# A change to a kernel

A Trainium2 kernel in raw Bass. Each change is traced through the code before it is run; then its result is given, and at the end why.

## The inputs

From the reference program:

~~~python
kernel_name = 'mk_vit_tower_cls_d1_tok_img1024_r4_9eadd8'
~~~

The reference program's inputs, by name, type and shape:

~~~text
x: float32 [8, 256, 256, 1]
cls_tok: float32 [1, 1, 256]
L0_tok_Wa: float32 [1024, 1]
L0_tok_ba: float32 [1]
L0_tok_Wd1: float32 [3072, 3]
L0_tok_bd1: float32 [3]
L0_tok_Wd2: float32 [12288, 3]
L0_tok_bd2: float32 [3]
L0_tok_Wd3: float32 [49152, 3]
L0_tok_bd3: float32 [3]
L0_attn_W_qkv: float32 [4, 256, 3072]
L0_attn_W_r: float32 [4, 256, 1024]
L0_attn_W_o: float32 [4, 1024, 256]
L0_attn_u: float32 [16, 64]
L0_attn_v: float32 [16, 64]
L0_attn_ln1_g: float32 [4, 256]
L0_attn_ln1_b: float32 [4, 256]
L0_attn_W_ff1: float32 [4, 256, 1024]
L0_attn_b_ff1: float32 [4, 1024]
L0_attn_W_ff2: float32 [4, 1024, 256]
L0_attn_b_ff2: float32 [4, 256]
L0_attn_ln2_g: float32 [4, 256]
L0_attn_ln2_b: float32 [4, 256]
L0_ffn_macro_w: float32 [256, 4]
L0_ffn_micro_w: float32 [4, 256, 2]
L0_ffn_gate_w: float32 [8, 256, 512]
L0_ffn_up_w: float32 [8, 256, 512]
L0_ffn_down_w: float32 [8, 512, 256]
~~~

## The kernel

This version passes the check below. Parts that the changes do not touch are left out, as marked.

~~~python
from contextlib import ExitStack
import numpy as np
import concourse.bass as bass
# ... lines 4 to 9 stand in the diff
P = 128
B = 8
IMG = 256
D = IMG
KC = D // P
S = IMG + 1
CLS = IMG
L, H, DH, DF = 4, 16, 64, 1024
HD = H * DH
NP = HD // P
QT = 2
FC = DF // P
EPS = 1e-5
WS = 16.0
NT = B * QT + 1
# ... lines 25 to 30 stand in the diff
SPLIT = 256
G1, B1, G2, B2, BF2, BF1 = 0, 2, 4, 6, 8, 10
PAR_COLS = 18
BF1W = PAR_COLS
PAR_ALL = BF1W + FC
def const_arrays():
    pos = np.arange(S - 1, -1, -1, dtype=np.float32)
    freq = (np.float32(1.0) / np.power(np.float32(10000.0), np.arange(0, D, 2, dtype=np.float32) / np.float32(D))).astype(np.float32)
    ang = pos[:, None] * freq[None, :]
    r = np.concatenate([np.sin(ang), np.cos(ang)], axis=-1).astype(np.float32)
    r = np.concatenate([r[1:], r[:1]], axis=0)
    rT = np.ascontiguousarray(r.T.reshape(KC, P, S).transpose(1, 0, 2))
    p = np.arange(P)
    head = 2 * np.arange(NP)[None, :] + (p[:, None] >= DH)
    hmask = (head[:, :, None] == np.arange(H)[None, None, :]).astype(np.float32)
    sel = np.zeros((P, NP, P), np.float32)
# ... lines 47 to 57 stand in the diff
        bias = sb("gate_bias", [P, 10])
        scale = sb("gate_scale", [P, 10])
        half = sb("half", [P, 2, B, 8, 32])
        det = [sb("det1", [P, B, 3, 128]), sb("det2", [P, B, 3, 32]), sb("det3", [P, B, 3, 8])]
        app = [sb("app1", [P, B, 4, 32]), sb("app2", [P, B, 2, 16]), sb("app3", [P, B, 1, 8])]
        junk = sb("junk", [P, 384])
        part = sb("part", [P, B, 10])
        z = sb("z", [P, B, 10])
        top = sb("top", [P, B, 3])
# ... lines 67 to 70 left out
        xt = sb("xt", [P, NT, D])
        stats = sb("stats", [P, NT, 6])
        mv = sb("mv", [P, NT, 2])
        rstd = sb("rstd", [P, 3, NT])
# ... lines 75 to 77 left out
        cls_row = sb("cls_row", [B, D])
        bank = [ctx.enter_context(nc.psum_tensor(f"ta{i}", [P, 512], F32)) for i in range(8)]
        ident = keep["ident"]
        img_in, wd_in, small_in = sem("img_in"), sem("wd_in"), sem("small_in")
        dve = sem("dve_step")
        const_ok, part_ok, tot_ok, logit_ok, exp_ok, rec_ok = map(sem, (
            "const_ok", "part_ok", "tot_ok", "logit_ok", "exp_ok", "rec_ok"))
        h0_out, h0_in, var_ok, ln_ok, y0_ok, xn_ok = map(sem, (
            "h0_out", "h0_in", "var_ok", "ln_ok", "y0_ok", "xn_ok"))
        tr_ok, hi_ok, lo_ok, hd_out = map(sem, ("tr_ok", "hi_ok", "lo_ok", "hd_out"))
        w_in = [sem("w_in0"), sem("w_in1")]
# ... lines 89 to 94 stand in the diff
            sp.dma_start(img[:, :, :, :], io["x"]).then_inc(img_in, 16)
            for i, n in enumerate(("wd3", "wd2", "wd1")):
                sp.dma_start(wd[i][:, :, :], io[n]).then_inc(wd_in, 16)
            sp.dma_start(wa[:, :], io["wa"]).then_inc(wd_in, 16)
            sp.dma_start(bias[:, :], io["gate_bias"].partition_broadcast(P)).then_inc(wd_in, 16)
            sp.dma_start(ident[:, :], io["c_ident"]).then_inc(small_in, 16)
            sp.dma_start(cls_row[:, :], io["cls_tok"].partition_broadcast(B)).then_inc(small_in, 16)
            for i in range(NW):
                if i >= 2:
                    sp.wait_ge(w_lo, i - 1)
                sp.dma_start(wst[:, i % 2, :].rearrange("p (j c) -> p j c", c=SPLIT),
                             io["w"][0, i * CJ:(i + 1) * CJ].rearrange("j p c -> p j c")).then_inc(w_in[i % 2], 16)
            sp.wait_ge(small_in, 32)
            sp.dma_start(io["h0"][B * IMG:TOKENS, :], cls_row[:, :]).then_inc(h0_out, 16)
# ... lines 109 to 115 left out
            sp.dma_start(xt[:, 0:NT - 1, :], io["h0"][0:B * IMG, :].rearrange("(t p) d -> p t d", p=P)).then_inc(h0_in, 16)
            sp.dma_start(xt[0:B, NT - 1, :], io["h0"][B * IMG:TOKENS, :]).then_inc(h0_in, 16)
            sp.wait_ge(lo_ok, B + 1)
            sp.dma_start(io["hd"].rearrange("b p n -> p b n"), hs[:, :, :, :, :].rearrange("p b t k s -> p b (t k s)")).then_inc(hd_out, 16)
            sp.wait_ge(hd_out, 16)
        @block.gpsimd
        def _(pool):
            pool.memset(ones[:, :], 1.0).then_inc(const_ok, 1)
            for a, b_, v in ((0, 1, -0.125), (1, 4, 0.125), (4, 7, 0.25), (7, 10, 0.5)):
                pool.memset(scale[:, a:b_], v).then_inc(const_ok, 1)
            pool.memset(mv[:, :, :], 1.0).then_inc(const_ok, 1)
        @block.scalar
        def _(act):
            nc.scalar.preload_act_table_set("natural_log_exp_and_others")
            for i in range(NW):
                act.wait_ge(w_in[i % 2], 16 * (i // 2 + 1))
                if i * 2048 >= C_O:
                    act.wait_ge(w_centred, i - C_O // 2048 + 1)
                act.activation(keep["w"][:, 0, i * 2048:(i + 1) * 2048], wst[:, i % 2, :], ACT.Copy, scale=WS).then_inc(w_hi, 1)
            act.wait_ge(logit_ok, 1)
            act.activation(e[:, :, :], z[:, :, :], ACT.Exp).then_inc(exp_ok, 1)
            act.wait_ge(var_ok, 1)
            act.activation(rstd[:, 0, :], rstd[:, 2, :], ACT.Ln).then_inc(ln_ok, 1)
            act.wait_ge(ln_ok, 1)
            act.activation(rstd[:, 1, :], rstd[:, 0, :], ACT.Exp, scale=-0.5).then_inc(y0_ok, 1)
            for b in range(B + 1):
                act.wait_ge(tr_ok, b + 1)
                if b < B:
                    dst, src = hs[:, b, 0, :, 0:IMG], bank[b][:, :].rearrange("p (k s) -> p k s", k=KC)
                else:
                    dst, src = hs[:, :, 0, :, CLS].rearrange("p b k -> p k b"), bank[0][:, 0:KC * B].rearrange("p (k b) -> p k b", k=KC)
                act.activation(dst, src, ACT.Copy).then_inc(hi_ok, 1)
        @block.vector
        def _(v):
            n = [0]
            def step(ins, wait=True):
                ins.then_inc(dve, 1)
                n[0] += 1
                if wait:
                    v.wait_ge(dve, n[0])
            def centre_weights(i):
# ... lines 157 to 160 left out
                v.tensor_tensor(t, t, wmean[:, :].unsqueeze(2).broadcast_to([P, CJ, SPLIT]), ALU.add).then_inc(w_centred, 1)
            def split_weights(i):
# ... lines 163 to 166 left out
                v.scalar_tensor_tensor(keep["w"][:, 1, c], wst[:, i % 2, :], WS, keep["w"][:, 0, c],
                                       ALU.mult, ALU.subtract).then_inc(w_lo, 1)
# ... lines 169 to 191 left out
            v.sem_inc(part_ok, 1)
# ... lines 193 to 200 left out
            v.tensor_tensor(z3, z3, top[:, :, :].unsqueeze(3).broadcast_to([P, B, 3, 3]), ALU.subtract).then_inc(logit_ok, 1)
# ... lines 202 to 248 left out
        def _(pe):
            pe.wait_ge(const_ok, 6)
            pe.wait_ge(part_ok, 1)
            pe.matmul(bank[0][:, 0:B * 10], ones[:, :], part[:, :, :].rearrange("p b m -> p (b m)"), start=True, stop=True).then_inc(tot_ok, 1)
            pe.wait_ge(small_in, 32)
            pe.wait_ge(xn_ok, 1)
            for b in range(B):
                for k in range(KC):
                    for j in range(QT):
                        t = pe.transpose(bank[b][:, (k * QT + j) * P:(k * QT + j + 1) * P], xt[:, QT * b + j, k * P:(k + 1) * P], ident[:, :])
                t.then_inc(tr_ok, 1)
            pe.wait_ge(lo_ok, 1)
            for k in range(KC):
                t = pe.transpose(bank[0][:, k * B:(k + 1) * B], xt[0:B, NT - 1, k * P:(k + 1) * P], ident[0:B, 0:B])
            t.then_inc(tr_ok, 1)
def layer_norm_rows(v, step, x, out, stats, mv, rstd, var_ok, y0_ok):
    rows = lambda t: P if t < NT - 1 else B
    for t in range(NT):
        step(v.bn_stats(stats[0:rows(t), t, :], x[0:rows(t), t, :]), t == NT - 1)
    for t in range(NT):
        step(v.bn_aggr(mv[0:rows(t), t, :], stats[0:rows(t), t, :]), t == NT - 1)
    var, y, y2 = rstd[:, 2, :], rstd[:, 1, :], rstd[:, 0, :]
    step(v.tensor_scalar(var, mv[:, :, 1], EPS, None, ALU.add))
    v.sem_inc(var_ok, 1)
    v.wait_ge(y0_ok, 1)
    step(v.tensor_tensor(y2, y, y, ALU.mult))
    step(v.tensor_tensor(y2, y2, var, ALU.mult))
    step(v.tensor_scalar(y2, y2, -0.5, 1.5, ALU.mult, ALU.add))
    step(v.tensor_tensor(y, y, y2, ALU.mult))
    for t in range(NT):
        step(v.tensor_scalar(out[0:rows(t), t, :], x[0:rows(t), t, :], mv[0:rows(t), t, 0:1], rstd[0:rows(t), 1, t:t + 1],
                             ALU.subtract, ALU.mult), t == NT - 1)
class At:
    def __init__(self, eng, g):
        self.eng, self.g, self.kept = eng, g, {}
    def __call__(self, per, off):
        if isinstance(self.g, int):
            return per * self.g + off
        if per not in self.kept:
            self.kept[per] = self.eng.snap(self.g * per)
        return self.kept[per] + off if off else self.kept[per]
    def put(self, reg, per, off):
        value = self(per, off)
        if isinstance(value, int):
            return value
        self.eng.reg_mov(reg, value)
        return reg
    def prepare(self, *pers):
        for per in pers:
            self(per, 0)
# ... lines 299 to 305 left out
        self.first, self.last, self.last_layer = first, last, last_layer
# ... lines 307 to 328 left out
E_CHUNKS = E_COLS // SPLIT
# ... lines 330 to 343 left out
def attention_stage(nc, io, keep):
    with ExitStack() as ctx:
        sb = lambda n, s, d=F32: ctx.enter_context(nc.sbuf_tensor(n, s, d))
        sem = lambda n: ctx.enter_context(nc.semaphore(n))
        W, ident, hcls = keep["w"], keep["ident"], keep["hcls"]
# ... lines 349 to 352 left out
        hmask = sb("hmask", [P, NP, H])
# ... lines 354 to 372 left out
        nb = sb("nb", [P, QT * H])
# ... lines 374 to 380 left out
        hid = pt[:, 0:4, :, :, :].rearrange("p h t k s -> p (h t k s)").rearrange("p (t f s) -> p t f s", t=2, f=FC)
        pkr = sb("pkr", [P, 2, 2, S], F16)
        sel = sb("sel", [P, NP, P], F16)
# ... lines 384 to 397 left out
        bank = [ctx.enter_context(nc.psum_tensor(f"bk{i}", [P, 512], F32)) for i in range(8)]
# ... lines 399 to 404 left out
        cs_done, s_done, t_done, clst_done, key_done = map(sem, ("cs_done", "s_done", "t_done", "clst_done", "key_done"))
# ... lines 406 to 425 left out
        block = ctx.enter_context(nc.Block())
        TERMS = ((0, 0), (0, 1), (1, 0))
# ... lines 428 to 434 left out
        flat = lambda t: t[:, :, :, :].rearrange("p t k s -> p (t k s)")
        @block.sync
        def _(sp):
# ... lines 438 to 447 left out
            count = sp.alloc_register("sp_count")
            def hold(signal, n):
                if not isinstance(n, int):
                    sp.reg_mov(count, n)
                    n = count
                sp.wait_ge(const_ok, CONST)
                sp.wait_ge(signal, n)
# ... lines 455 to 459 left out
            def stack(at):
                hold(proj_lo, at(16, 16))
                hold(s_done, at(32, 0))
                for a in range(2):
                    rows = slice(64 * a, 64 * a + 64)
# ... lines 465 to 480 left out
            def body(at, l, b, kind):
                at.prepare(2, 4, 8, 16)
                n0 = chunks_before(at, l, kind)
                at1 = At(sp, at.g + 1)
# ... lines 485 to 537 left out
        def _(pool):
            count, count2 = pool.alloc_register("pool_count"), pool.alloc_register("pool_count2")
# ... lines 540 to 609 left out
            def body(at, l, b, kind):
                at1 = At(pool, at.g + 1)
# ... lines 612 to 630 left out
        def _(pe):
            mm = pe.matmul
            count = pe.alloc_register("pe_count")
# ... lines 634 to 645 left out
            def project_v(at, u):
                tt, half = divmod(u, 2)
                c0 = C_QKV + 2 * HD + half * 512
# ... lines 649 to 652 left out
            def class_v():
                for half in range(2):
                    c0 = C_QKV + 2 * HD + half * 512
# ... lines 656 to 687 left out
            first = At(pe, 0)
# ... lines 689 to 698 left out
            def body(at, l, b, kind):
                at1 = At(pe, at.g + 1)
# ... lines 701 to 828 left out
        def _(act):
# ... lines 830 to 865 left out
            first = At(act, 0)
# ... lines 867 to 881 left out
            def body(at, l, b, kind):
                at1, atl, atl1 = At(act, at.g + 1), At(act, l), At(act, l + 1)
                act.wait_ge(sc_ok, at(1, 1))
                act.activation(ec[:, :], ec[:, :], ACT.Exp, bias=nbc[:, 0:1], scale=-1.0, accum_out=sumc[:, 0:1]).then_inc(ec_ok, 1)
                for h in range(H):
                    for qt in range(QT):
                        act.wait_ge(s_ok, at(32, 2 * h + qt + 1))
                        act.activation(E[:, h % 2, qt, :], E[:, h % 2, qt, :], ACT.Exp, bias=nb[:, 2 * h + qt:2 * h + qt + 1],
                                       scale=-1.0, accum_out=sums[:, qt, h:h + 1]).then_inc(e_ok, 1)
# ... lines 891 to 953 left out
        def _(v):
            n = [0]
            count = v.alloc_register("dve_count")
# ... lines 957 to 992 left out
            def class_q(at):
                v.wait_ge(proj_lo, at(16, 16))
                for a in range(2):
                    rows = slice(DH * a, DH * a + DH)
# ... lines 997 to 1007 left out
            first = At(v, 0)
# ... lines 1009 to 1030 left out
            def body(at, l, b, kind):
                at1, atl, atl1 = At(v, at.g + 1), At(v, l), At(v, l + 1)
# ... lines 1033 to 1038 left out
                for h in range(H):
# ... lines 1040 to 1042 left out
                    for qt in range(QT):
# ... lines 1044 to 1046 left out
                        v.tensor_tensor_reduce(E[:, h % 2, qt, :], bank[qt][:, 0:S], cb[:, h, :], -SCORE, 3e38,
                                               ALU.add, ALU.min, nb[:, 2 * h + qt:2 * h + qt + 1]).then_inc(s_ok, 1)
# ... lines 1049 to 1056 left out
                    if h == 3:
                        v.wait_ge(pc_hi, at(1, 1))
                        v.tensor_tensor(pt[:, :, 1, :, CLS], bank[6][:, 0:QT * H].rearrange("p (k h) -> p h k", k=QT),
                                        pt[:, :, 0, :, CLS], ALU.subtract).then_inc(pc_lo, 1)
# ... lines 1061 to 1067 left out
                v.reciprocal(rs[:, :, :], sums[:, :, :]).then_inc(rs_ok, 1)
                v.wait_ge(ec_ok, at(1, 1))
                v.tensor_copy(ecr[:, 0, :], ec[:, CLS:S]).then_inc(rs_ok, 1)
                v.reciprocal(ecr[:, 1, :], sumc[:, :]).then_inc(rs_ok, 1)
                p_part(at, H - 1)
                v.wait_ge(key_hi, at(2, 2))
                v.tensor_tensor(pkr[0:H, 1, :, 0:IMG], bank[6][0:H, :].rearrange("p (t s) -> p t s", t=2),
                                pkr[0:H, 0, :, 0:IMG], ALU.subtract).then_inc(key_lo, 1)
                v.tensor_tensor(pkr[0:H, 1, :, CLS:S], ecr[:, :, :], pkr[0:H, 0, :, CLS:S], ALU.subtract).then_inc(key_lo, 1)
# ... lines 1077 to 1095 left out
                for m in range(KC):
# ... lines 1097 to 1099 left out
                    v.tensor_scalar(x[:, m, :], bank[4 + m][:, 0:S], 1.0 / WS, None, ALU.mult).then_inc(x1_ok, 1)
# ... lines 1101 to 1106 left out
                v.scalar_tensor_tensor(y[:, :], t1[:, :], 1.5, y[:, :], ALU.add, ALU.mult).then_inc(newton1, 1)
# ... lines 1108 to 1115 left out
                for k in range(KC):
                    v.wait_ge(z1_hi, at(2, k + 1))
                    v.scalar_tensor_tensor(hmid[:, 1, k, :], x[:, k, :], par[:, B1 + k:B1 + k + 1], hmid[:, 0, k, :],
                                           ALU.add, ALU.subtract).then_inc(z1_lo, 1)
# ... lines 1120 to 1127 left out
                def hidden_lo(j):
                    v.wait_ge(ff1_hi, at(8, j + 1))
                    if j % 2:
                        v.wait_ge(relu_ok, at(4, j // 2 + 1))
                        v.tensor_tensor(hid[:, 1, j, :], rel[:, 1, :], hid[:, 0, j, :], ALU.subtract).then_inc(ff1_lo, 1)
                    else:
                        v.wait_ge(rel_ok, at(4, j // 2 + 1))
                        v.scalar_tensor_tensor(hid[:, 1, j, :], rel[:, 0, :], 1.0 / WS, hid[:, 0, j, :],
                                               ALU.mult, ALU.subtract).then_inc(ff1_lo, 1)
                for j in range(0, FC, 2):
                    v.wait_ge(ff1_hi, at(8, j + 1))
                    v.wait_ge(ff1_lo, at(8, max(j - 1, 0)))
                    v.tensor_scalar(rel[:, 0, :], bank[FB[j % 3]][:, 0:S], par[:, BF1W + j:BF1W + j + 1], 0.0, ALU.add, ALU.max).then_inc(rel_ok, 1)
# ... lines 1141 to 1145 left out
                for m in range(KC):
                    if m == KC - 1:
                        sum_squares(sq2_ok, at(2, 2), sum2_ok)
                    v.wait_ge(sq2_ok, at(2, m + 1))
                    v.tensor_scalar(x[:, m, :], bank[4 + m][:, 0:S], 1.0 / WS, par[:, BF2 + m:BF2 + m + 1], ALU.mult, ALU.add).then_inc(x2_ok, 1)
            iterations(v, body)
            variance_y(y2_ok, L * B, 7, vy_ok)
def expert_stage(nc, io, keep):
    with ExitStack() as ctx:
        sb = lambda n, s, d=F32: ctx.enter_context(nc.sbuf_tensor(n, s, d))
# ... lines 1156 to 1164 stand in the diff
        rstd = sb("rstd2", [P, 3, NT])
        rw = sb("rw", [P, KC, E_G + E_N])
        rw2 = sb("rw2", [P, 2, KC, E_G + E_N], F16)
        s_ = sb("route_s", [P, NT, E_G + E_N])
# ... lines 1169 to 1227 stand in the diff
            act.wait_ge(var_ok, 1)
            act.activation(rstd[:, 0, :], rstd[:, 2, :], ACT.Ln).then_inc(ln_ok, 1)
            act.wait_ge(ln_ok, 1)
            act.activation(rstd[:, 1, :], rstd[:, 0, :], ACT.Exp, scale=-0.5).then_inc(y0_ok, 1)
            for b in range(B + 1):
                act.wait_ge(tr_done, b + 1)
# ... lines 1234 to 1259 stand in the diff
            def step(ins, wait=True):
                ins.then_inc(dve, 1)
                n[0] += 1
# ... lines 1263 to 1272 stand in the diff
                if b < B:
                    r = y[:, QT * b:QT * b + QT, :]
                    src = bank[b][:, :].rearrange("p (j d) -> p j d", j=QT)
                else:
# ... lines 1277 to 1284 stand in the diff
                src, dst = images(b)
                v.tensor_tensor(dst(1), src, dst(0), ALU.subtract).then_inc(xt_lo, 1)
            v.wait_ge(rexp_ok, 2)
# ... lines 1288 to 1341 stand in the diff
            pe.wait_ge(identh_ok, 1)
            pe.wait_ge(ha_in, 16)
            for b in range(B + 1):
                if b == B:
                    pe.wait_ge(h1_ok, 1)
                for j in range(QT if b < B else 1):
                    for k in range(KC):
                        for t in range(2):
                            lhs = ha[:, b, t, k, j * P:(j + 1) * P] if b < B else ha[:, :, t, k, CLS]
                            out = bank[b % B][0:P if b < B else B, j * D + k * P:j * D + (k + 1) * P]
# ... lines 1352 to 1354 left out
            for b in range(B):
                for k in range(KC):
                    for j in range(QT):
                        r = pe.transpose(bank[b][:, (k * QT + j) * P:(k * QT + j + 1) * P], xn[:, QT * b + j, k * P:(k + 1) * P], ident[:, :])
                r.then_inc(tr_done, 1)
            pe.wait_ge(xt_lo, 1)
            for k in range(KC):
                r = pe.transpose(bank[0][:, k * B:(k + 1) * B], xn[0:B, NT - 1, k * P:(k + 1) * P], ident[0:B, 0:B])
            r.then_inc(tr_done, 1)
            pe.wait_ge(xt_lo, B + 1)
            n = E_G + E_N
            for t in range(NT):
# ... lines 1367 to 1410 stand in the diff
        sb = lambda n, s, d=F32: ctx.enter_context(nc.sbuf_tensor(n, s, d))
        keep = {"ident": sb("ident", [P, P])}
        with ExitStack() as inner:
            keep["w"] = inner.enter_context(nc.sbuf_tensor("w_sb", [P, 2, W_COLS], F16))
            keep["hcls"] = inner.enter_context(nc.sbuf_tensor("hcls", [P, 2, KC, B], F16))
            token_stage(nc, io, keep)
            attention_stage(nc, io, keep)
        expert_stage(nc, io, keep)
def laid_out(i):
    g = lambda n: np.asarray(i[n])
# ... lines 1421 to 1447 left out
    io = {n[3:-5]: nc.dram_tensor(n, a.shape, mybir.dt.from_np(a.dtype), kind="ExternalInput").ap() for n, a in arrays.items()}
# ... lines 1449 to 1451 left out
~~~

## The check

Each version is built for the chip and then run in the instruction-level simulator with its race detector on. The run must end, and the outputs must be finite and agree with the reference within bounds. A version can fail by a data race, a semaphore race, a deadlock, NaN or inf, wrong values, a read of memory that it has not written, or a refusal by the build. The simulator fills memory that was never written with NaN and refuses most reads of bytes that still belong to an earlier tile.

## Change 1, to the kernel above

~~~diff
--- before.py
+++ after.py
@@ -4,6 +4,7 @@
 from concourse import mybir
 F32 = mybir.dt.float32
 F16 = mybir.dt.float16
+I32 = mybir.dt.int32
 ALU = mybir.AluOpType
 ACT = mybir.ActivationFunctionType
 AX = mybir.AxisListType
@@ -25,6 +26,8 @@
 E_N, E_F, E_G, E_K = 8, 512, 4, 2
 EFC = E_F // P
 TOKENS = B * S
+SLOT_TILES = (TOKENS + E_G * (P - 1)) // P
+ROW = D + E_K
 C_QKV, C_R, C_1, C_O, C_2 = 0, 6144, 8192, 10240, 12288
 W_COLS = 14336
 E_COLS = 3072
@@ -47,11 +50,17 @@
     for c in range(NP):
         for m in range(P):
             sel[2 * c + (m >= DH), c, m] = 1.0
-    return {"c_rT": rT, "c_hmask": hmask, "c_sel": sel, "c_ident": np.eye(P, dtype=np.float32)}
+    upper = (p[:, None] < p[None, :]).astype(np.float32)
+    steps = np.concatenate([P * np.arange(NT), np.arange(SLOT_TILES)]).astype(np.float32)
+    row_on = (p[:, None] < B).astype(np.float32)
+    return {"c_upper": upper, "c_steps": steps, "c_row_on": row_on, "c_rT": rT, "c_hmask": hmask, "c_sel": sel, "c_ident": np.eye(P, dtype=np.float32)}
 def token_stage(nc, io, keep):
     with ExitStack() as ctx:
         sb = lambda n, s, d=F32: ctx.enter_context(nc.sbuf_tensor(n, s, d))
-        sem = lambda n: ctx.enter_context(nc.semaphore(n))
+        used = []
+        def sem(n):
+            used.append(ctx.enter_context(nc.semaphore(n)))
+            return used[-1]
         img = sb("img", [P, B, 8, 64])
         wd = [sb("wd_l1", [P, 384, 3]), sb("wd_l2", [P, 96, 3]), sb("wd_l3", [P, 24, 3])]
         wa = sb("wa", [P, 8])
@@ -89,6 +98,7 @@
         w_hi, w_lo, w_centred = map(sem, ("w_hi", "w_lo", "w_centred"))
         NW = W_COLS // 2048
         CJ = 2048 // SPLIT
+        ctx.callback(clear, nc, used)
         block = ctx.enter_context(nc.Block())
         @block.sync
         def _(sp):
@@ -1156,9 +1166,15 @@
         sem = lambda n: ctx.enter_context(nc.semaphore(n))
         ident = keep["ident"]
         ident_h = sb("ident_h", [P, P], F16)
+        upper = sb("upper", [P, P])
+        upper_h = sb("upper_h", [P, P], F16)
+        ones_h = sb("ones_h", [P, P], F16)
+        steps = sb("steps", [P, NT + SLOT_TILES])
+        row_on = sb("row_on", [P, 1])
         ha = sb("ha", [P, B, 2, KC, S], F16)
         y = sb("y_rows", [P, NT, D])
-        xn = sb("xn_rows", [P, NT, D])
+        xn = sb("xn_rows", [P, NT, ROW])
+        back = xn
         xT = sb("xT_cols", [P, 2, KC, TOKENS], F16)
         stats = sb("stats2", [P, NT, 6])
         mv = sb("mv2", [P, NT, 2])
@@ -1169,59 +1185,117 @@
         top = sb("route_top", [P, NT, 1])
         val = sb("route_val", [P, NT, 1])
         eq = sb("route_eq", [P, NT, E_G])
+        eq_h = sb("route_eq_h", [P, NT, E_G], F16)
         rem = sb("route_rem", [P, NT, 1])
         pair_sum = sb("route_pair", [P, NT, E_G])
-        wgt = sb("route_w", [P, E_N, NT])
-        we = sb("we_sb", [P, 2, E_CHUNKS, 2, SPLIT], F16)
-        gs = sb("gate_silu", [P, 2, 512])
-        hf = sb("hidden_f", [P, 2, 512])
-        hd = sb("hidden", [P, 2, 2, EFC, 512], F16)
-        hc = sb("hidden_cls", [P, 2, EFC, B], F16)
+        share = sb("route_share", [P, NT, E_G, E_K])
+        total = sb("slot_total", [P, NT, E_G])
+        upto = sb("slot_upto", [P, 2, NT, E_G])
+        cmp = sb("slot_cmp", [P, E_G, SLOT_TILES])
+        tiles_n = sb("slot_tiles", [P, E_G])
+        end = sb("slot_end", [P, E_G])
+        base = sb("slot_base", [P, E_G])
+        place = sb("slot_place", [P, NT, E_G])
+        slot_f = sb("slot_f", [P, NT])
+        slot = sb("slot", [P, NT], I32)
+        group_f = sb("group_f", [P, SLOT_TILES])
+        group = sb("group", [P, SLOT_TILES], I32)
+        zero = sb("zero_row", [P, ROW])
+        we = sb("we_sb", [P, E_N, E_CHUNKS, 2, SPLIT], F16)
+        xs = sb("xs", [P, 2, ROW])
+        xt = sb("xt_slots", [P, 2, 2, KC, P], F16)
+        ys = sb("ys", [P, 2, D])
+        gs = sb("gate_silu", [P, E_K, E_F])
+        hf = sb("hidden_f", [P, E_K, E_F])
+        hid = sb("hidden", [P, E_K, 2, E_F], F16)
         bank = [ctx.enter_context(nc.psum_tensor(f"ex{i}", [P, 512], F32)) for i in range(8)]
-        ha_in, h0_in, rw_in = map(sem, ("ha_in", "h0_in3", "rw_in"))
-        we_in = [sem("we_in0"), sem("we_in1")]
+        ha_in, h0_in, rw_in, we_in, zeros_in = map(sem, ("ha_in", "h0_in3", "rw_in", "we_in", "zeros_in"))
+        scattered, out_done = map(sem, ("scattered", "out_done"))
+        gathered_by = [sem(f"gathered{i}") for i in range(4)]
+        xs_in, ys_out = [sem("xs_in0"), sem("xs_in1")], [sem("ys_out0"), sem("ys_out1")]
         zero_ok, identh_ok, res_done, h1_ok, var_ok, y0_ok, ln_ok, xn_ok = map(sem, (
             "zero_ok", "identh_ok", "res_done", "h1_ok", "var_ok3", "y0_ok3", "ln_ok3", "xn_ok3"))
-        tr_done, xt_hi, xt_lo, route_done, rexp_ok, route_ok, dve = map(sem, (
-            "tr_done", "xt_hi", "xt_lo", "route_done", "rexp_ok", "route_ok", "dve_step3"))
-        gu_done, silu_ok, hf_ok, h_hi, h_lo, dn_done, acc_ok, out_done = map(sem, (
-            "gu_done", "silu_ok", "hf_ok", "h_hi", "h_lo", "dn_done", "acc_ok", "out_done"))
+        tr_done, xt_hi, xt_lo, route_done, rexp_ok, dve = map(sem, (
+            "tr_done", "xt_hi", "xt_lo", "route_done", "rexp_ok", "dve_step3"))
+        eq_ok, rank_done, slot_ok, weights_ok = map(sem, ("eq_ok", "rank_done", "slot_ok", "weights_ok"))
+        x_done, x_hi, x_lo, down_done, y_ok, added = map(sem, ("x_done", "x_hi", "x_lo", "down_done", "y_ok", "added"))
+        per_expert = lambda n: [sem(f"{n}{k}") for k in range(E_K)]
+        gu_done, silu_ok, h_ok, t_done, hid_hi, hid_lo = map(per_expert, ("gu_done", "silu_ok", "h_ok", "ht_done", "hid_hi", "hid_lo"))
         TERMS = ((0, 0), (0, 1), (1, 0))
-        GATE, UP, DOWN = 0, 1024, 2048
-        BLOCKS = [(i * 512, 512) for i in range(4)] + [(B * IMG, B)]
-        PER = len(BLOCKS) * EFC
+        GATE, UP, DOWN = 0, 1024 // SPLIT, 2048 // SPLIT
+        ZEROS = 4
+        FCH = E_F // SPLIT
         cols = lambda t: slice(t * P, (t + 1) * P) if t < NT - 1 else slice(B * IMG, TOKENS)
         rows = lambda t: P if t < NT - 1 else B
-        ORDER = (("h", 0), ("h", 1), ("d", 0), ("h", 2), ("d", 1), ("h", 3), ("h", 4), ("d", 2), ("d", 3), ("d", 4))
-        tiles = lambda n: range(4 * n, 4 * n + 4) if n < 4 else (NT - 1,)
         block = ctx.enter_context(nc.Block())
         def images(b):
             if b < B:
                 return bank[b][:, :].rearrange("p (k s) -> p k s", k=KC), (lambda t: xT[:, t, :, b * IMG:(b + 1) * IMG])
             return bank[0][:, 0:KC * B].rearrange("p (k b) -> p k b", k=KC), (lambda t: xT[:, t, :, B * IMG:TOKENS])
-        def hidden(nb, t, f):
-            return hd[:, nb % 2, t, f, :] if nb < 4 else hc[:, t, f, :]
+        def slot_tiles(eng, tile):
+            with eng.Fori(0, SLOT_TILES // 2 - 1) as i:
+                for parity in range(2):
+                    tile(At(eng, eng.snap(i * 2 + parity)), parity, False)
+            for parity in range(2):
+                tile(At(eng, SLOT_TILES - 2 + parity), parity, parity == 1)
         @block.sync
         def _(sp):
+            count = sp.alloc_register("sp_count3")
             sp.dma_start(ha[:, :, :, :, :].rearrange("p b t k s -> p b (t k s)"), io["hd"].rearrange("b p n -> p b n")).then_inc(ha_in, 16)
             sp.dma_start(y[:, 0:NT - 1, :], io["h0"][0:B * IMG, :].rearrange("(t p) d -> p t d", p=P)).then_inc(h0_in, 16)
             sp.dma_start(y[0:B, NT - 1, :], io["h0"][B * IMG:TOKENS, :]).then_inc(h0_in, 16)
             sp.dma_start(rw[:, :, :], io["rw"]).then_inc(rw_in, 16)
+            sp.dma_start(upper[:, :], io["c_upper"]).then_inc(rw_in, 16)
+            sp.dma_start(steps[:, :], io["c_steps"].partition_broadcast(P)).then_inc(rw_in, 16)
+            sp.dma_start(row_on[:, :], io["c_row_on"]).then_inc(rw_in, 16)
+            sp.wait_ge(zero_ok, ZEROS)
+            sp.dma_start(io["xs"].rearrange("(j p) c -> p j c", p=P), zero[:, :].unsqueeze(1).broadcast_to([P, SLOT_TILES, ROW])).then_inc(zeros_in, 16)
             for e in range(E_N):
-                if e >= 2:
-                    sp.wait_ge(dn_done, NT * (e - 1))
-                sp.dma_start(we[:, e % 2, :, :, :].rearrange("p j t c -> p j (t c)"),
-                             io["we_split"][e * E_CHUNKS:(e + 1) * E_CHUNKS].rearrange("j p t c -> p j (t c)")).then_inc(we_in[e % 2], 16)
+                sp.dma_start(we[:, e, :, :, :].rearrange("p j t c -> p j (t c)"),
+                             io["we_split"][e * E_CHUNKS:(e + 1) * E_CHUNKS].rearrange("j p t c -> p j (t c)")).then_inc(we_in, 16)
+            def hold(signal, n):
+                if not isinstance(n, int):
+                    sp.reg_mov(count, n)
+                    n = count
+                sp.wait_ge(zero_ok, ZEROS)
+                sp.wait_ge(signal, n)
+            def load(j, parity):
+                sp.dma_start(xs[:, parity, :], io["xs"][bass.ds(j * P, P), :]).then_inc(xs_in[parity], 16)
+            def tile(at, parity, last):
+                hold(y_ok, at(1, 1))
+                sp.dma_start(io["ys"][bass.ds(at(P, 0), P), :], ys[:, parity, :]).then_inc(ys_out[parity], 16)
+                if not isinstance(at.g, int):
+                    hold(x_done, at(1, 1))
+                    hold(h_ok[1], at(1, 1))
+                    load(at(1, 2), parity)
+            sp.wait_ge(scattered, 16 * NT)
+            for j in range(2):
+                load(j, j)
+            slot_tiles(sp, tile)
             for b in range(B):
-                sp.wait_ge(acc_ok, NT * (E_N - 1) + QT * (b + 1))
+                sp.wait_ge(added, QT * (b + 1))
                 sp.dma_start(io["out"][b, 1:S, :].rearrange("(j p) d -> p j d", p=P), y[:, QT * b:QT * b + QT, :]).then_inc(out_done, 16)
-            sp.wait_ge(acc_ok, NT * E_N)
+            sp.wait_ge(added, NT)
             sp.dma_start(io["out"][:, 0, :], y[0:B, NT - 1, :]).then_inc(out_done, 16)
             sp.wait_ge(out_done, 16 * (B + 1))
         @block.gpsimd
         def _(pool):
             pool.memset(mv[:, :, :], 1.0).then_inc(zero_ok, 1)
             pool.memset(s_[:, :, :], 0.0).then_inc(zero_ok, 1)
+            pool.memset(zero[:, :], 0.0).then_inc(zero_ok, 1)
+            pool.memset(ones_h[:, :], 1.0).then_inc(zero_ok, 1)
+            pool.wait_ge(zeros_in, 16)
+            pool.wait_ge(slot_ok, 1)
+            pool.wait_ge(weights_ok, 1)
+            for t in range(NT):
+                r = rows(t)
+                pool.indirect_dma_start(io["xs"], bass.IndirectOffsetOnAxis(slot[0:r, t:t + 1], 0), xn[0:r, t, :], None).then_inc(scattered, 16)
+            pool.wait_ge(scattered, 16 * NT)
+            for i in range(2):
+                pool.wait_ge(ys_out[i], 16 * SLOT_TILES // 2)
+            for t in range(NT):
+                r = rows(t)
+                pool.indirect_dma_start(back[0:r, t, 0:D], None, io["ys"], bass.IndirectOffsetOnAxis(slot[0:r, t:t + 1], 0)).then_inc(gathered_by[t % 4], 16)
         @block.scalar
         def _(act):
             nc.scalar.preload_act_table_set("natural_log_exp_and_others")
@@ -1234,26 +1308,33 @@
                 src, dst = images(b)
                 act.activation(dst(0), src, ACT.Copy).then_inc(xt_hi, 1)
             act.wait_ge(route_done, 1)
-            act.wait_ge(zero_ok, 2)
+            act.wait_ge(zero_ok, ZEROS)
             n = E_G + E_N
             act.activation(s_[:, 0:NT - 1, :], bank[1][:, 0:(NT - 1) * n].rearrange("p (t n) -> p t n", n=n), ACT.Exp, scale=-1.0 / WS).then_inc(rexp_ok, 1)
             act.activation(s_[0:B, NT - 1, :], bank[1][0:B, (NT - 1) * n:NT * n], ACT.Exp, scale=-1.0 / WS).then_inc(rexp_ok, 1)
             nc.scalar.preload_act_table(ACT.Silu)
-            def expert(at):
-                i = 0
-                for kind, nb in ORDER:
-                    if kind == "d":
-                        continue
-                    w = BLOCKS[nb][1]
-                    for f in range(EFC):
-                        act.wait_ge(gu_done, at(PER, i + 1))
-                        act.activation(gs[:, f % 2, 0:w], bank[f % 2][:, 0:w], ACT.Silu, scale=1.0 / WS).then_inc(silu_ok, 1)
-                        act.wait_ge(hf_ok, at(PER, i + 1))
-                        act.activation(hidden(nb, 0, f), hf[:, f % 2, 0:w], ACT.Copy).then_inc(h_hi, 1)
-                        i += 1
-            with act.Fori(0, E_N // 2) as ep:
-                for eo in range(2):
-                    expert(At(act, act.snap(ep * 2 + eo)))
+            def rows_hi(at, parity):
+                act.wait_ge(x_done, at(1, 1))
+                act.activation(xt[:, parity, 0, :, :].rearrange("p k s -> p (k s)"), bank[7][:, 0:D], ACT.Copy).then_inc(x_hi, 1)
+            def silu(at, k):
+                act.wait_ge(gu_done[k], at(1, 1))
+                act.wait_ge(h_ok[k], at(1, 0))
+                act.activation(gs[:, k, :], bank[2 * k][:, :], ACT.Silu, scale=1.0 / WS).then_inc(silu_ok[k], 1)
+            def hidden_hi(at, k):
+                act.wait_ge(t_done[k], at(1, 1))
+                act.activation(hid[:, k, 0, :], bank[4 + k][:, :], ACT.Copy).then_inc(hid_hi[k], 1)
+            def tile(at, parity, last):
+                at1 = At(act, at.g + 1)
+                if not last:
+                    rows_hi(at1, 1 - parity)
+                silu(at, 1)
+                hidden_hi(at, 0)
+                if not last:
+                    silu(at1, 0)
+                hidden_hi(at, 1)
+            rows_hi(At(act, 0), 0)
+            silu(At(act, 0), 0)
+            slot_tiles(act, tile)
         @block.vector
         def _(v):
             n = [0]
@@ -1263,10 +1344,11 @@
                 if wait:
                     v.wait_ge(dve, n[0])
             v.tensor_copy(ident_h[:, :], ident[:, :]).then_inc(identh_ok, 1)
-            v.wait_ge(rw_in, 16)
+            v.wait_ge(rw_in, 16 * 4)
             step(v.tensor_scalar(rw[:, :, :], rw[:, :, :], WS, None, ALU.mult))
             step(v.tensor_copy(rw2[:, 0, :, :], rw[:, :, :]))
             step(v.tensor_tensor(rw2[:, 1, :, :], rw[:, :, :], rw2[:, 0, :, :], ALU.subtract))
+            step(v.tensor_copy(upper_h[:, :], upper[:, :]))
             v.wait_ge(h0_in, 32)
             for b in range(B + 1):
                 v.wait_ge(res_done, b + 1)
@@ -1277,8 +1359,8 @@
                     r, src = y[0:B, NT - 1, :], bank[0][0:B, 0:D]
                 v.tensor_tensor(r, src, r, ALU.add).then_inc(h1_ok, 1)
             v.wait_ge(h1_ok, B + 1)
-            v.wait_ge(zero_ok, 2)
-            layer_norm_rows(v, step, y, xn, stats, mv, rstd, var_ok, y0_ok)
+            v.wait_ge(zero_ok, ZEROS)
+            layer_norm_rows(v, step, y, xn[:, :, 0:D], stats, mv, rstd, var_ok, y0_ok)
             v.sem_inc(xn_ok, 1)
             for b in range(B + 1):
                 v.wait_ge(xt_hi, b + 1)
@@ -1288,54 +1370,92 @@
             step(v.tensor_scalar(s_[:, :, :], s_[:, :, :], 1.0, None, ALU.add))
             step(v.reciprocal(s_[:, :, :], s_[:, :, :]))
             g, m = s_[:, :, 0:E_G], s_[:, :, E_G:].rearrange("p t (g e) -> p t g e", e=E_K)
-            step(v.tensor_reduce(top[:, :, :], g, AX.X, ALU.max))
-            step(v.tensor_tensor(eq[:, :, :], g, top[:, :, :].broadcast_to([P, NT, E_G]), ALU.is_equal), False)
-            step(v.tensor_scalar(val[:, :, :], top[:, :, :], 1e-9, None, ALU.add))
-            step(v.reciprocal(val[:, :, :], val[:, :, :]), False)
+            step(v.tensor_reduce(top[:, :, :], g, AX.X, ALU.max), False)
             step(v.memset(rem[:, :, :], 1.0))
-            step(v.tensor_tensor(val[:, :, :], val[:, :, :], top[:, :, :], ALU.mult))
-            step(v.tensor_scalar(val[:, :, :], val[:, :, :], 1.0 / WS, None, ALU.mult))
+            step(v.tensor_tensor(eq[:, :, :], g, top[:, :, :].broadcast_to([P, NT, E_G]), ALU.is_equal))
             for i in range(E_G):
                 step(v.tensor_tensor(eq[:, :, i:i + 1], eq[:, :, i:i + 1], rem[:, :, :], ALU.mult))
                 step(v.tensor_tensor(rem[:, :, :], rem[:, :, :], eq[:, :, i:i + 1], ALU.subtract))
+            step(v.tensor_scalar(eq[:, NT - 1, :], eq[:, NT - 1, :], row_on[:, 0:1], None, ALU.mult))
+            v.tensor_copy(eq_h[:, :, :], eq[:, :, :]).then_inc(eq_ok, 1)
+            v.wait_ge(rank_done, 1)
+            tg = lambda bk: bank[bk][:, 0:NT * E_G].rearrange("p (t g) -> p t g", g=E_G)
+            step(v.tensor_copy(total[:, :, :], tg(3)), False)
+            step(v.tensor_copy(upto[:, 0, :, :], tg(3)))
+            now, reach = 0, 1
+            while reach < NT:
+                a, b_ = upto[:, now, :, :], upto[:, 1 - now, :, :]
+                step(v.tensor_copy(b_[:, 0:reach, :], a[:, 0:reach, :]), False)
+                step(v.tensor_tensor(b_[:, reach:NT, :], a[:, reach:NT, :], a[:, 0:NT - reach, :], ALU.add))
+                now, reach = 1 - now, 2 * reach
+            upto_n = upto[:, now, :, :]
+            step(v.tensor_tensor(cmp[:, :, 0:NT], upto_n[:, NT - 1, :].unsqueeze(2).broadcast_to([P, E_G, NT]),
+                                 steps[:, 0:NT].unsqueeze(1).broadcast_to([P, E_G, NT]), ALU.is_gt))
+            step(v.tensor_reduce(tiles_n[:, :], cmp[:, :, 0:NT], AX.X, ALU.add))
+            step(v.tensor_copy(end[:, 0:1], tiles_n[:, 0:1]))
+            for i in range(1, E_G):
+                step(v.tensor_tensor(end[:, i:i + 1], end[:, i - 1:i], tiles_n[:, i:i + 1], ALU.add))
+            step(v.tensor_tensor(base[:, :], end[:, :], tiles_n[:, :], ALU.subtract))
+            step(v.tensor_scalar(base[:, :], base[:, :], float(P), None, ALU.mult))
+            step(v.tensor_tensor(place[:, :, :], tg(2), upto_n, ALU.add))
+            step(v.tensor_tensor(place[:, :, :], place[:, :, :], total[:, :, :], ALU.subtract))
+            step(v.tensor_tensor(place[:, :, :], place[:, :, :], base[:, :].unsqueeze(1).broadcast_to([P, NT, E_G]), ALU.add))
+            step(v.tensor_tensor(place[:, :, :], place[:, :, :], eq[:, :, :], ALU.mult))
+            step(v.tensor_reduce(slot_f[:, :], place[:, :, :], AX.X, ALU.add))
+            step(v.tensor_copy(slot[:, :], slot_f[:, :]))
+            step(v.tensor_tensor(cmp[:, 0:E_G - 1, :], steps[:, NT:].unsqueeze(1).broadcast_to([P, E_G - 1, SLOT_TILES]),
+                                 end[:, 0:E_G - 1].unsqueeze(2).broadcast_to([P, E_G - 1, SLOT_TILES]), ALU.is_ge))
+            step(v.tensor_reduce(group_f[:, :], cmp[:, 0:E_G - 1, :].rearrange("p g j -> p j g"), AX.X, ALU.add))
+            step(v.tensor_copy(group[:, :], group_f[:, :]))
+            v.sem_inc(slot_ok, 1)
+            step(v.tensor_scalar(val[:, :, :], top[:, :, :], 1e-9, None, ALU.add))
+            step(v.reciprocal(val[:, :, :], val[:, :, :]))
+            step(v.tensor_tensor(val[:, :, :], val[:, :, :], top[:, :, :], ALU.mult))
             step(v.tensor_tensor(eq[:, :, :], eq[:, :, :], val[:, :, :].broadcast_to([P, NT, E_G]), ALU.mult))
             step(v.tensor_reduce(pair_sum[:, :, :], m, AX.X, ALU.add))
             step(v.tensor_scalar(pair_sum[:, :, :], pair_sum[:, :, :], 1e-9, None, ALU.add))
             step(v.reciprocal(pair_sum[:, :, :], pair_sum[:, :, :]))
             step(v.tensor_tensor(eq[:, :, :], eq[:, :, :], pair_sum[:, :, :], ALU.mult))
             for i in range(E_K):
-                out = wgt[:, :, :].rearrange("p (g e) t -> p e t g", e=E_K)[:, i]
-                step(v.tensor_tensor(out, m[:, :, :, i], eq[:, :, :], ALU.mult))
-            v.sem_inc(route_ok, 1)
-            def expert(at, e):
-                v.wait_ge(acc_ok, at(NT, 0))
-                i = j = 0
-                for kind, nb in ORDER:
-                    if kind == "h":
-                        w = BLOCKS[nb][1]
-                        if nb < 2:
-                            v.wait_ge(dn_done, at(NT, 0))
-                        elif nb < 4:
-                            v.wait_ge(dn_done, at(NT, 4 * (nb - 1)))
-                        for f in range(EFC):
-                            v.wait_ge(silu_ok, at(PER, i + 1))
-                            v.wait_ge(h_lo, at(PER, max(i - 1, 0)))
-                            v.scalar_tensor_tensor(hf[:, f % 2, 0:w], bank[2 + f % 2][:, 0:w], 1.0 / WS, gs[:, f % 2, 0:w],
-                                                   ALU.mult, ALU.mult).then_inc(hf_ok, 1)
-                            v.wait_ge(h_hi, at(PER, i + 1))
-                            v.tensor_tensor(hidden(nb, 1, f), hf[:, f % 2, 0:w], hidden(nb, 0, f), ALU.subtract).then_inc(h_lo, 1)
-                            i += 1
-                    else:
-                        for t in tiles(nb):
-                            v.wait_ge(dn_done, at(NT, j + 1))
-                            r = rows(t)
-                            v.scalar_tensor_tensor(y[0:r, t, :], bank[4 + j % 4][0:r, 0:D], wgt[0:r, e, t:t + 1], y[0:r, t, :],
-                                                   ALU.mult, ALU.add).then_inc(acc_ok, 1)
-                            j += 1
-            with v.Fori(0, E_N // 2) as ep:
-                for eo in range(2):
-                    e = v.snap(ep * 2 + eo)
-                    expert(At(v, e), e)
+                step(v.tensor_tensor(share[:, :, :, i], m[:, :, :, i], eq[:, :, :], ALU.mult))
+            for i in range(E_K):
+                step(v.tensor_reduce(xn[:, :, D + i], share[:, :, :, i], AX.X, ALU.add))
+            v.sem_inc(weights_ok, 1)
+            def rows_lo(at, parity):
+                v.wait_ge(x_hi, at(1, 1))
+                v.tensor_tensor(xt[:, parity, 1, :, :].rearrange("p k s -> p (k s)"), bank[7][:, 0:D],
+                                xt[:, parity, 0, :, :].rearrange("p k s -> p (k s)"), ALU.subtract).then_inc(x_lo, 1)
+            def hidden(at, parity, k):
+                v.wait_ge(silu_ok[k], at(1, 1))
+                v.wait_ge(t_done[k], at(1, 0))
+                v.scalar_tensor_tensor(hf[:, k, :], bank[2 * k + 1][:, :], xs[:, parity, D + k:D + k + 1], gs[:, k, :],
+                                       ALU.mult, ALU.mult).then_inc(h_ok[k], 1)
+            def hidden_lo(at, k):
+                v.wait_ge(hid_hi[k], at(1, 1))
+                v.tensor_tensor(hid[:, k, 1, :], bank[4 + k][:, :], hid[:, k, 0, :], ALU.subtract).then_inc(hid_lo[k], 1)
+            def tile(at, parity, last):
+                at1 = At(v, at.g + 1)
+                if not last:
+                    rows_lo(at1, 1 - parity)
+                hidden(at, parity, 1)
+                hidden_lo(at, 0)
+                if not last:
+                    hidden(at1, 1 - parity, 0)
+                hidden_lo(at, 1)
+                if isinstance(at.g, int):
+                    stored = 16 * (at.g // 2)
+                else:
+                    stored = at(8, -8 * parity)
+                v.wait_ge(ys_out[parity], stored)
+                v.wait_ge(down_done, at(1, 1))
+                v.tensor_scalar(ys[:, parity, :], bank[6][:, 0:D], 1.0 / (WS * WS), None, ALU.mult).then_inc(y_ok, 1)
+            rows_lo(At(v, 0), 0)
+            hidden(At(v, 0), 0, 0)
+            slot_tiles(v, tile)
+            for t in range(NT):
+                r = rows(t)
+                v.wait_ge(gathered_by[t % 4], 16 * (t // 4 + 1))
+                v.tensor_tensor(y[0:r, t, :], y[0:r, t, :], back[0:r, t, 0:D], ALU.add).then_inc(added, 1)
         @block.tensor
         def _(pe):
             mm = pe.matmul
@@ -1367,44 +1487,77 @@
                 for i, (k, a, m) in enumerate((k, a, m) for k in range(KC) for a in range(2) for m in range(2)):
                     r = mm(bank[1][0:rows(t), t * n:(t + 1) * n], xT[:, m, k, cols(t)], rw2[:, a, k, :], start=i == 0, stop=i == 7)
             r.then_inc(route_done, 1)
-            pe.wait_ge(rexp_ok, 2)
-            pe.wait_ge(route_ok, 1)
-            def expert(at, eo, loads):
-                pe.wait_ge(we_in[eo], loads)
-                i = j = 0
-                for kind, nb in ORDER:
-                    if kind == "h":
-                        c0, w = BLOCKS[nb]
-                        for f in range(EFC):
-                            pe.wait_ge(hf_ok, at(PER, max(i - 1, 0)))
-                            for base, bk in ((GATE, f % 2), (UP, 2 + f % 2)):
-                                for q, (k, (a, m)) in enumerate((k, t) for k in range(KC) for t in TERMS):
-                                    c = base + k * E_F + f * P
-                                    r = mm(bank[bk][:, 0:w], we[:, eo, c // SPLIT, a, c % SPLIT:c % SPLIT + P], xT[:, m, k, c0:c0 + w], start=q == 0, stop=q == 5)
-                            r.then_inc(gu_done, 1)
-                            i += 1
-                    else:
-                        last_h = 4 * (nb + 1) if nb < 4 else PER
-                        pe.wait_ge(h_lo, at(PER, last_h))
-                        for ti, t in enumerate(tiles(nb)):
-                            pe.wait_ge(acc_ok, at(NT, max(j - 3, 0)))
-                            r0 = rows(t)
-                            s0 = slice(ti * P, ti * P + r0)
-                            for q, (f, (a, m)) in enumerate((f, tm) for f in range(EFC) for tm in TERMS):
-                                c = DOWN + f * D
-                                r = mm(bank[4 + j % 4][0:r0, 0:D], hidden(nb, m, f)[:, s0], we[:, eo, c // SPLIT, a, :],
-                                       start=q == 0, stop=q == EFC * 3 - 1)
-                            r.then_inc(dn_done, 1)
-                            j += 1
-            with pe.Fori(0, E_N // 2) as ep:
-                for eo in range(2):
-                    expert(At(pe, pe.snap(ep * 2 + eo)), eo, pe.snap(ep * 16 + 16))
+            pe.wait_ge(zero_ok, ZEROS)
+            pe.wait_ge(eq_ok, 1)
+            flat = eq_h[:, :, :].rearrange("p t g -> p (t g)")
+            mm(bank[2][:, 0:NT * E_G], upper_h[:, :], flat, start=True, stop=True)
+            mm(bank[3][:, 0:NT * E_G], ones_h[:, :], flat, start=True, stop=True).then_inc(rank_done, 1)
+            def chosen(at):
+                j = at(1, 0)
+                return pe.value_load(group[0:1, bass.ds(j, 1)] if not isinstance(j, int) else group[0:1, j:j + 1], min_val=0, max_val=E_G - 1)
+            def transpose_rows(at, parity, loads):
+                pe.wait_ge(xs_in[parity], loads)
+                pe.wait_ge(x_lo, at(1, 0))
+                for k in range(KC):
+                    r = pe.transpose(bank[7][:, k * P:(k + 1) * P], xs[:, parity, k * P:(k + 1) * P], ident[:, :])
+                r.then_inc(x_done, 1)
+            def gate_up(at, parity, k, g):
+                if k == 0:
+                    pe.wait_ge(x_lo, at(1, 1))
+                pe.wait_ge(h_ok[k], at(1, 0))
+                for first, bk in ((GATE, 2 * k), (UP, 2 * k + 1)):
+                    for i, (q, (a, m)) in enumerate((q, t) for q in range(KC) for t in TERMS):
+                        w = we[:, bass.ds(g * E_K + k, 1), first + q * FCH:first + (q + 1) * FCH, a, :]
+                        r = mm(bank[bk][:, :], xt[:, parity, m, q, :], w.rearrange("p e j c -> p (e j) c"), start=i == 0, stop=i == 5)
+                r.then_inc(gu_done[k], 1)
+            def transpose_hidden(at, k):
+                pe.wait_ge(h_ok[k], at(1, 1))
+                pe.wait_ge(hid_lo[k], at(1, 0))
+                for f in range(EFC):
+                    r = pe.transpose(bank[4 + k][:, f * P:(f + 1) * P], hf[:, k, f * P:(f + 1) * P], ident[:, :])
+                r.then_inc(t_done[k], 1)
+            def down(at, k, g):
+                pe.wait_ge(hid_lo[k], at(1, 1))
+                if k == 0:
+                    pe.wait_ge(y_ok, at(1, 0))
+                for i, (f, (a, m)) in enumerate((f, t) for f in range(EFC) for t in TERMS):
+                    w = we[:, bass.ds(g * E_K + k, 1), DOWN + f, a, :].rearrange("p e c -> p (e c)")
+                    r = mm(bank[6][:, 0:D], hid[:, k, m, f * P:(f + 1) * P], w, start=k + i == 0, stop=(k == E_K - 1 and i == EFC * 3 - 1))
+                if k == E_K - 1:
+                    r.then_inc(down_done, 1)
+            def tile(at, parity, last):
+                g = chosen(at)
+                at1 = At(pe, at.g + 1)
+                if not last:
+                    g1 = chosen(at1)
+                    loads = 16 * ((at.g + 1) // 2 + 1) if isinstance(at.g, int) else at(8, 16 + 8 * parity)
+                    transpose_rows(at1, 1 - parity, loads)
+                gate_up(at, parity, 1, g)
+                transpose_hidden(at, 0)
+                if not last:
+                    gate_up(at1, 1 - parity, 0, g1)
+                transpose_hidden(at, 1)
+                down(at, 0, g)
+                down(at, 1, g)
+            pe.wait_ge(we_in, 16 * E_N)
+            pe.wait_ge(slot_ok, 1)
+            transpose_rows(At(pe, 0), 0, 16)
+            gate_up(At(pe, 0), 0, 0, chosen(At(pe, 0)))
+            slot_tiles(pe, tile)
+def clear(nc, semaphores):
+    with nc.Block() as block:
+        @block.gpsimd
+        def _(pool):
+            for s in semaphores:
+                pool.sem_clear(s)
 def vit_tower(nc, io):
     half = lambda n, s: nc.dram_tensor(n, s, F16, kind="Internal").ap()
     io["hd"] = half("hd_dram", [B, P, 2 * KC * S])
     io["w_split"] = half("w_split_dram", [L, P, 2, W_COLS])
     io["we_split"] = half("we_split_dram", [E_N * E_CHUNKS, P, 2, SPLIT])
     io["cc"] = nc.dram_tensor("cc_dram", [H * S], F32, kind="Internal").ap()
+    io["xs"] = nc.dram_tensor("xs_dram", [SLOT_TILES * P, ROW], F32, kind="Internal").ap()
+    io["ys"] = nc.dram_tensor("ys_dram", [SLOT_TILES * P, D], F32, kind="Internal").ap()
     io["vbd"] = half("vbd_dram", [B, VBD_IMAGE])
     io["h0"] = nc.dram_tensor("h0_dram", [TOKENS, D], F32, kind="Internal").ap()
     with ExitStack() as ctx:
~~~

### Trace

1. The hunks, in order.
- `I32` is added.
- `SLOT_TILES` = (2056 + 4·127)//128 = 20 and `ROW` = 258 are added.
- `const_arrays` gains `c_upper`, `c_steps` (17 + 20 = 37 values) and `c_row_on`.
- `token_stage` collects its semaphores in `used` and registers `ctx.callback(clear, nc, used)`.
- The expert stage's buffers change: `xn` becomes [P, 17, 258], `back` aliases it, `we` holds all eight experts, and slot tables and `xs`, `xt`, `ys`, `hid` appear.
- Semaphores: `gathered_by` has four, `xs_in` and `ys_out` two each, and six names come in pairs per expert.
- SP loads constants, zeroes DRAM `xs`, loads experts, then streams slot tiles and outputs.
- GpSimd does the memsets, 17 scatters and 17 gathers.
- ACT, DVE and PE get routing ranks and a pipeline over 20 slot tiles, with banks 0–3 for gate/up, 4–5 for transposed hidden, 6 for down and 7 for rows.
- `clear` and DRAM `xs`, `ys` are added.

2. Token-stage clear. The block is entered after the callback is registered, so it exits first, then `clear` opens a block of its own, then the semaphores are released. The printed DMA counts in that stage end in a wait, such as `sp.wait_ge(hd_out, 16)`; the waits for `wd_in` are in lines left out. No printed line leaves an increment outstanding.

3. Space, per partition. `ha` 16448, `y` 17408, `xn` 17544, `xT` 16448, `we` 8·12·2·256·2 = 98304: 166152 bytes. `zero`, `xs`, `xt`, `ys` add 1032 + 2064 + 2048 + 2048; `gs`, `hf`, `hid` add 12288. The sum is 185632, plus about 5 KB of small tables. The Trainium skill's SBUF page gives about 208 KiB usable, so the margin exceeds 15 KiB.

4. Constants and zeros. Pool increments `zero_ok` four times, which is `ZEROS`. `rw_in` gets four DMAs and the DVE waits 64. `upper_h` is written under a waited step before `eq_ok`, and PE waits `zero_ok` for `ones_h`. Is the zero fill ordered before the scatter? Yes: `pool.wait_ge(zeros_in, 16)`.

5. Routing arithmetic. `upper[k,m]` is 1 for k<m, so bank 2 holds the rank within a tile and bank 3 the tile total. The scan runs with reach 1, 2, 4, 8, 16, giving an inclusive prefix; subtracting `total` makes it exclusive. `eq[:, NT - 1, :]` is masked with `row_on`, so 120 absent rows count as nothing. Tiles per group count n > 128t for t = 0..16, which reaches 17 for n = 2056. The sum of ceilings is at most 20. `group` counts three ends, hence 0..3. The slots are distinct and below 2560.

6. PSUM reuse. Bank 1 is read by ACT's exponentials, and PE no longer waits `rexp_ok`. Could `gate_up` overwrite bank 1 too early? PE waits `slot_ok`, which the DVE raises after `v.wait_ge(rexp_ok, 2)`. Banks 2 and 3 are read by the DVE before `slot_ok`. Earlier image transposes were consumed under `xt_lo` B + 1. Closed.

7. Pipeline, tile 0. PE: `transpose_rows(1)` needs `x_lo` 1, which `rows_lo(0)` gives. `gate_up(0,1)` needs 0. `transpose_hidden(0,0)` needs `h_ok[0]` 1, from the prologue `hidden`. `gate_up(1,0)` needs `x_lo` 2 and `h_ok[0]` 1. `transpose_hidden(0,1)` needs `h_ok[1]` 1, and `down` needs `hid_lo` 1.
ACT: x_done 2, gu_done[1] 1, t_done[0] 1, gu_done[0] 2, t_done[1] 1. DVE: x_hi 2, silu_ok[1] 1, hid_hi[0] 1, silu_ok[0] 2, hid_hi[1] 1, down_done 1. Each comes from an earlier item of another queue, so there is no cycle.

8. Counts in the loop. `Fori(0, 9)` covers tiles 0..17; 18 and 19 are static. For tile 7 (parity 1) PE waits `xs_in[0]` ≥ 8·7 + 24 = 80, the fifth even load (tile 8). For tile 18, 16·(19//2 + 1) = 160, the tenth odd load. `stored` for tile 7 is 56 − 8 = 48, three earlier odd stores. The load of j+2 follows `x_done` and `h_ok[1]` at j+1, so only one load per parity is in flight while a wait is open. These counters are sound.

9. Buffers in the loop. `xt[parity]` for j+2 is rewritten after x_done of j+2; PE issues those transposes after gate/up of j, and its matmuls finish in program order. `hid` is rewritten after t_done j+2, behind `down` of j. `gs` waits `h_ok`, `hf` waits `t_done`, bank 6 waits `y_ok`.
Scaling: gate is divided by 16; up and down each carry 16, removed by `1.0 / (WS * WS)`. The share is applied through `xs[:, parity, D + k]`.

10. Scatter. Seventeen scatters increment `scattered`, and both readers wait for the full 16·17 = 272, which only all of them can give. The rows are distinct. The Trainium skill does not say how the checker regards rows chosen by indices; the addresses themselves are disjoint.

11. Gather. Pool waits `scattered` 272, then 160 on each of `ys_out` (ten stores each), so `ys` is complete and `xn` may be overwritten. It then issues, with no wait inside the loop,
`pool.indirect_dma_start(back[0:r, t, 0:D], ...).then_inc(gathered_by[t % 4], 16)`.
The reader is `v.wait_ge(gathered_by[t % 4], 16 * (t // 4 + 1))`.
Is there one gather in flight per semaphore? `gathered_by[0]` receives t = 0, 4, 8, 12, 16; the others receive four each. For t = 0 the DVE waits for 16. Gather 0 and gather 4 can both be in flight, since pool never waits between them.

12. Can part of gather 4 meet the wait meant for gather 0? The Trainium skill's DMA page says the 16 increments come from engines that finish independently, and that two DMAs in flight on one semaphore can let a wait pass before the earlier has landed; it asks for one semaphore per in-flight slot. Queue order on GpSimd does not order completions. With 15 increments from gather 0 and one from gather 4, value 16 is reached while rows of `back[:, 0, :]` still hold normalised values.
The same holds for t = 4 (32) against t = 8, and so on. The first wait that is unique is the one at the full total: t = 16 for semaphore 0 (80), and t = 13, 14, 15 for the others (64). Waits for t = 0..12 are all ambiguous. No DVE action feeds back to pool to close this.

13. Outputs. `added` is incremented by the DVE alone, and SP waits QT·(b+1), then NT. `out_done` is waited in full at 144. Nothing further.

14. Weighing. Pipeline, banks, slots and space hold. The fault is the four shared `gathered_by` semaphores: thirteen waits can be met by increments of different gathers. The ambiguity is in the program on every schedule; a stale read of `back` is its consequence on some schedules only. The forecast is a semaphore race, reported at the gather waits.

Verdict before the run: it fails with a semaphore race (chance of passing: 24 in 100).

### Result

The version failed with a semaphore race.

~~~text
SemaphoreRace: DVE (I-14551) waits for semaphore $228 gathered0 >= 16, which can be met by Pool (I-14101) (incremented it to 16) and also by Pool (I-14137) (incremented it to 64): on hardware the wait may pass after either.
~~~

## Trying a fix

Steps 11 and 12 found this: the DVE's wait for `gathered0` at 16 belongs to gather t = 0, while the Pool increment to 64 belongs to a later gather on that semaphore. Pool must see each gather complete before reissuing on its semaphore; four may still overlap.

~~~diff
--- before.py
+++ after.py
@@ -1296,4 +1296,6 @@
             for t in range(NT):
                 r = rows(t)
+                if t >= 4:
+                    pool.wait_ge(gathered_by[t % 4], 16 * (t // 4))
                 pool.indirect_dma_start(back[0:r, t, 0:D], None, io["ys"], bass.IndirectOffsetOnAxis(slot[0:r, t:t + 1], 0)).then_inc(gathered_by[t % 4], 16)
         @block.scalar
~~~

Gather 4 now follows Pool's wait for 16 on `gathered0`, so its increments come after all those the DVE counts; the same holds at 32, 48 and 64, and on the other three semaphores. Pool waits only for its own earlier gathers, so no cycle arises. No buffer or semaphore is added. The remaining risk is a second fault that this one hid, such as in the indexed accesses, the clear or the outputs. Chance of passing: 80 in 100.

The patched version passed the check.

The run confirms that holding each gather behind the previous one on its semaphore cures the race; the patched version was not run on a chip. It gives up overlap: at most four gathers are in flight, where up to seventeen could be. "Pool must see each gather complete" is too strong: the DVE could instead wait for the full totals, 80 and 64, before its first add, which keeps all gathers free to overlap.

## Why change 1 failed

An increment that a wait does not count is safe if it is ordered after the wait or after the increments that the wait counted; the uncounted gathers were ordered after neither. Before the change there were no gathers, and a load reused `we_in[e % 2]` only behind `dn_done`. A chip is exposed too (not run): DVE could add normalised rows still in `back`. The DMA page that step 12 cites reports stale reads from this pattern on trn2.

The trace in hindsight. The trace's forecast was right, and step 12 decided it; its list of ambiguous waits and of full totals holds. Step 3 is false in "about 5 KB of small tables": the printed tables come to 6880 bytes, so the total is 192512 against about 212,800, and the margin claim survives. The result settles that indexed gathers are held to the shared-semaphore rule. Step 10's doubt about indexed scatter rows is settled by the patched version, which leaves the scatters unchanged and passes. Step 2 leaned on left-out lines for `wd_in`, and its claim that the printed DMA counts end in a wait is too wide: `img_in`, `h0_out` and `h0_in` have no printed wait either.

To carry over. When several DMAs share a semaphore, check for each wait that every increment it does not count is ordered after the wait, or after the increments that it counts. A wait for the full total leaves none uncounted, and an issuer that waits for the earlier DMAs before it reuses the semaphore gives the second order.
